# A change to a kernel

A Trainium2 kernel in raw Bass. Each change is traced through the code before it is run; then its result is given, and at the end why.

## The inputs

From the reference program:

~~~python
kernel_name = 'mk_conv_attn_hybrid_d2_conv_nhwc768_r4_8cf580'
~~~

The reference program's inputs, by name, type and shape:

~~~text
x: float32 [4, 16, 16, 192]
L0_conv_in_proj_w: float32 [192, 192]
L0_conv_conv_w: float32 [96, 1, 3, 3]
L0_conv_conv_b: float32 [96]
L0_conv_x_proj_w: float32 [4, 44, 96]
L0_conv_dt_projs_w: float32 [4, 96, 12]
L0_conv_dt_projs_b: float32 [4, 96]
L0_conv_A_logs: float32 [384, 16]
L0_conv_Ds: float32 [384]
L0_conv_out_norm_g: float32 [96]
L0_conv_out_norm_b: float32 [96]
L0_conv_out_proj_w: float32 [192, 96]
L1_attn_w_qkv: float32 [576, 192]
L1_attn_b_qkv: float32 [576]
L1_attn_w_proj: float32 [192, 192]
L1_attn_b_proj: float32 [192]
L1_attn_projection: float32 [64, 16]
L1_ffn_Wq: float32 [192, 192]
L1_ffn_bq: float32 [192]
L1_ffn_Wk: float32 [192, 192]
L1_ffn_bk: float32 [192]
L1_ffn_Wv: float32 [192, 192]
L1_ffn_bv: float32 [192]
L1_ffn_Wr: float32 [192, 12]
L1_ffn_br: float32 [12]
L1_ffn_Wo: float32 [192, 192]
L1_ffn_bo: float32 [192]
L1_ffn_ln_g: float32 [192]
L1_ffn_ln_b: float32 [192]
~~~

## The kernel

This version passes the check below. Parts that the changes do not touch are left out, as marked.

~~~python
from contextlib import ExitStack
import concourse.bass as bass
from concourse import mybir
F32 = mybir.dt.float32
BF16 = mybir.dt.bfloat16
ALU = mybir.AluOpType
ACT = mybir.ActivationFunctionType
AX_X = mybir.AxisListType.X
P = 128
IMAGES, SIDE, CH = 4, 16, 192
L = SIDE * SIDE
HALVES = 2
IMG = IMAGES // HALVES
TOK = IMG * L
TILES = TOK // P
CK = CH // 2
DI, NS, RANK, DIRS = 96, 16, 12, 4
GRP = P // NS
UNITS = DI // GRP
CHUNK = 32
CHUNKS = DI // CHUNK
PER_CHUNK = CHUNK // GRP
XROWS = RANK + 2 * NS
GN_SIZE = CH // 32
HEADS, HD, FEAT, TOPK = 12, 16, 64, 6
HPC = CK // HD
PAIRS = HEADS // 2
KERNEL_EPS = 0.001
RING = 3
SLOTS = 3
STATE_SLOTS = 4
# ... lines 32 to 38 stand in the diff
BESIDE_SECOND = 60
ADD_Y = 3
ACC_ROWS = IMG * (SIDE + 2) - 2
SCANS = HALVES * DIRS
SLOT_COUNT = SCANS * UNITS
FINAL_RING = 8
ATTN_STEPS = (["yT", "yn", "gT", "o", "tn", "tT", "q0", "q1", "q2", "kv00", "kv01", "kv10", "kv11", "cx", "at", "aT",
               "p", "un", "hT", "lg", "cr"])
FFN_STEPS = ["wq", "wk", "wv", "fq", "fk", "fv"] + [f"h{j}" for j in range(TOPK + 2)] + ["cT", "fo", "rn"]
WEIGHT_STEPS = (["w_out", "w_pbd"] + [f"w_qk{i}{rc}{c}" for i in range(2) for rc in range(2) for c in range(2)]
                + ["w_v", "w_proj", "w_f0", "w_f1", "w_f2"])
PE_COST = {"q0": 2.4, "q1": 2.4, "q2": 2.4, "kv00": 2.3, "kv01": 2.3, "kv10": 2.3, "kv11": 2.3, "cx": 3, "at": 3.5, "wq": 2, "wk": 2,
           "wv": 2, "fq": 2.4, "fk": 2.4, "fv": 2, "o": 3, "p": 3, "lg": 4, "h0": 3, "h1": 3.5, "h2": 3.5, "h3": 3.5, "h4": 3.5, "h5": 3.5}
PE_COST_ELSE = 1.5
NO_PRODUCT = {"yn", "tn", "un", "rn", "conv0", "conv1", "silu"}
def side_work():
    beside = [[] for _ in range(SLOT_COUNT)]
    for at, step in ((1, "xh"), (3, "conv0"), (4, "conv1"), (6, "silu"), (8, "z")):
        beside[at].append((step, 1))
    for i, step in enumerate(WEIGHT_STEPS):
        beside[12 + 2 * i].append((step, 0))
    order = [(step, n) for step in ATTN_STEPS + FFN_STEPS for n in (0, 1)]
    first = DIRS * UNITS + 5
    with_costs = [PE_COST.get(step, PE_COST_ELSE) for step, _ in order[:BESIDE_SECOND]]
    done = 0.0
    for u in range(first, SLOT_COUNT):
        while order and done < sum(with_costs) * (u + 1 - first) / (SLOT_COUNT - first) - 1e-6:
            done += PE_COST.get(order[0][0], PE_COST_ELSE)
            beside[u].append(order.pop(0))
    attn = [(step, n) for step in ATTN_STEPS for n in (2, 3)]
    rest = []
    while attn:
        rest += attn[:2] + order[:1]
        attn, order = attn[2:], order[1:]
    rest += order + [(step, n) for step in FFN_STEPS for n in (2, 3)]
    return beside, rest
def products(step, n):
    if step in NO_PRODUCT:
        return []
    if step in WEIGHT_STEPS:
        return [step]
    if step[0] == "h" and step[1:].isdigit():
# ... lines 81 to 97 stand in the diff
    plan, held = {}, [0] * FINAL_RING
    for i, name in enumerate(names):
        at = i % RING if i < early else (i - early) % FINAL_RING
        plan[name] = (i, at, held[at])
        held[at] += 1
    return plan
def hybrid_kernel(nc, x, in_proj_w, conv_w, conv_b, x_proj_w, dt_w, dt_b, A_logs, Ds, norm_g, norm_b, out_proj_w,
                  w_qkv, b_qkv, w_proj, b_proj, projection, Wq, bq, Wk, bk, Wv, bv, Wr, br, Wo, bo, ln_g, ln_b, out):
    ring = ring_plan()
    x_d = x.rearrange("b h w c -> (b h w) c").rearrange("(t p) c -> p t c", p=P)
    out_d = out.rearrange("b h w c -> (b h w) c").rearrange("(t p) c -> p t c", p=P)
    with ExitStack() as ctx:
        ctx.enter_context(nc.allow_non_contiguous_dma(reason="small parameter vectors"))
        def sb(name, shape, dt=F32):
            return ctx.enter_context(nc.sbuf_tensor(name, shape, dt))
        def shared(name, *tenants):
            def words(shape, dt):
                n = 1
                for d in shape[1:]:
                    n *= d
                return n * (2 if dt == BF16 else 4) // 4
            room = sb(name, [P, max(sum(words(*t) for t in tenant) for tenant in tenants)])
            views = []
            for tenant in tenants:
                at = 0
                for shape, dt in tenant:
                    ap = room[0:shape[0], at:at + words(shape, dt)]
                    at += words(shape, dt)
# ... lines 126 to 131 left out
                    views.append(ap)
# ... lines 133 to 160 left out
        a_log = sb("a_log", [P, DIRS * UNITS])
        a_neg = sb("a_neg", [P, DIRS * UNITS])
# ... lines 163 to 175 left out
        inw, xpw, dtw, alog, ze, tn = shared("room_h", [([DI, 2, CH], F32), ([XROWS, DIRS, DI], F32), ([DI, DIRS, RANK], F32),
                                                        ([DIRS * UNITS, P], F32)], [([P, TILES, DI], F32)],
# ... lines 178 to 196 left out
        step2 = sb("step2", [DI, 2, TOK])
        hi = sb("hi", [DI, 2, TOK], BF16)
        mid = sb("mid", [DI, 2, TOK], BF16)
        lo = sb("lo", [DI, 2, TOK], BF16)
# ... lines 201 to 205 left out
        fq.append(xs_room[:, 0, 0, :].rearrange("p (c l) -> p c l", c=2))
# ... lines 207 to 244 left out
        S = {n: sem("s_" + n) for n in (
            "w_in w_xp w_alog w_small w_gb w_qkv w_proj w_ffn w_wo w_bo zeroed const const2 ones ident filled repl small neg_a "
            "gn_turned gn_stats gn_dev gn_var gn_eps gn_rsqrt gn_bias xn padded z_kept gate_e gate_s conv conv_e xs0 xs "
            "a_exp sp_t sp_s sp_l sp_max sp_in sp_exp sp_ln step hi rest mid lo stack bc_step bc_inp decay drive state outp y_mm y_ev y_part "
# ... lines 249 to 257 left out
        beside, rest = side_work()
        def fetched(eng, name):
            eng.wait_ge(S["filled"], ring[name][0] + 1)
        def reuse(eng, name):
            _, at, held = ring[name]
            if held:
                eng.wait_ge(free[at], held)
# ... lines 265 to 272 left out
        def _(sp):
            for h in range(HALVES):
                sp.dma_start(x_tok[:, h * TILES:(h + 1) * TILES, :], x_d[:, h * TILES:(h + 1) * TILES, :]).then_inc(S["x"][h], 16)
            sp.dma_start(inw[:], in_proj_w.rearrange("(o p) c -> p o c", p=DI)).then_inc(S["w_in"], 16)
            sp.dma_start(xpw[:], x_proj_w.rearrange("k r c -> r k c")).then_inc(S["w_xp"], 16)
            sp.dma_start(dtw[:], dt_w.rearrange("k c r -> c k r")).then_inc(S["w_xp"], 16)
            sp.dma_start(alog[:], A_logs.rearrange("(g c) n -> g (c n)", c=GRP)).then_inc(S["w_alog"], 16)
            sp.dma_start(cw[:], conv_w.rearrange("c a y x -> c (a y x)")).then_inc(S["w_small"], 16)
            sp.dma_start(cb[:, 0:1], conv_b.rearrange("(c a) -> c a", a=1)).then_inc(S["w_small"], 16)
            sp.dma_start(dtb[:], dt_b.rearrange("k c -> c k")).then_inc(S["w_small"], 16)
            sp.dma_start(dsk[:], Ds.rearrange("(k c) -> c k", c=DI)).then_inc(S["w_small"], 16)
            sp.dma_start(opw[:], out_proj_w.rearrange("(o p) c -> p o c", p=CK)).then_inc(S["w_in"], 16)
            for i, v in enumerate((norm_g, norm_b)):
                sp.dma_start(gb[:, i, 0:DI], v.rearrange("(a c) -> a c", a=1).to_broadcast([P, DI])).then_inc(S["w_gb"], 16)
            for i, v in enumerate((ln_g, ln_b)):
                sp.dma_start(gb[:, 2 + i, :], v.rearrange("(a c) -> a c", a=1).to_broadcast([P, CH])).then_inc(S["w_gb"], 16)
            sp.dma_start(qkvw[:, :, 0:CH], w_qkv.rearrange("(o p) c -> p o c", p=CK)).then_inc(S["w_qkv"], 16)
            sp.dma_start(qkvw[:, :, CH], b_qkv.rearrange("(o p) -> p o", p=CK)).then_inc(S["w_qkv"], 16)
            sp.dma_start(proj[:], projection).then_inc(S["w_qkv"], 16)
            sp.dma_start(pjw[:, :, 0:CH], w_proj.rearrange("(o p) c -> p o c", p=CK)).then_inc(S["w_proj"], 16)
            sp.dma_start(pjw[:, :, CH], b_proj.rearrange("(o p) -> p o", p=CK)).then_inc(S["w_proj"], 16)
            for i, (w, b) in enumerate(((Wq, bq), (Wk, bk), (Wv, bv))):
                sp.dma_start(fw[:, i, :, :], w.rearrange("(o p) c -> p o c", p=CK)).then_inc(S["w_ffn"], 16)
                sp.dma_start(fT[:, i, :, CH], b.rearrange("(o p) -> p o", p=CK)).then_inc(S["w_ffn"], 16)
            sp.dma_start(wr[0:CK, :, :], Wr.rearrange("(o p) c -> p o c", p=CK)).then_inc(S["w_wo"], 16)
            sp.dma_start(wr[CK:CK + 1, 1, :], br.rearrange("(a c) -> a c", a=1)).then_inc(S["w_wo"], 16)
            sp.dma_start(wo[:], Wo.rearrange("(o p) c -> p o c", p=CK)).then_inc(S["w_wo"], 16)
            for i in range(IMG):
                sp.dma_start(wos[i][CK:CK + 1, :], bo.rearrange("(a c) -> a c", a=1)).then_inc(S["w_bo"], 16)
            for n in range(SCANS):
# ... lines 303 to 309 stand in the diff
            for n in range(IMAGES):
                h, b = n // IMG, n % IMG
                sp.wait_ge(S["fin"], n + 1)
                sp.dma_start(out_d[:, 2 * n:2 * n + 2, :], res[:, 2 * b:2 * b + 2, :]).then_inc(S["outd"][b], 16)
            for b in range(IMG):
                sp.wait_ge(S["outd"][b], 16 * HALVES)
        @block.gpsimd
        def _(pool):
            g = nc.gpsimd
            g.memset(ident[:], 0.0).then_inc(S["zeroed"], 1)
            g.memset(avg6[:], 1.0 / GN_SIZE).then_inc(S["zeroed"], 1)
            g.memset(pmask[:], 1.0).then_inc(S["zeroed"], 1)
            g.memset(band[:], 1.0).then_inc(S["zeroed"], 1)
            g.memset(spread[:], 0.0).then_inc(S["zeroed"], 1)
            g.memset(dmatch[:], 0.0).then_inc(S["zeroed"], 1)
            g.memset(tri[:], 1.0).then_inc(S["zeroed"], 1)
            pool.wait_ge(S["zeroed"], 7)
            g.affine_select(out=ident[:], in_=ident[:], pattern=[[-1, P]], compare_op=ALU.not_equal, fill=1.0,
                            base=0, channel_multiplier=1).then_inc(S["ident"], 1)
            avg = avg6[:].rearrange("p (g e) -> p g e", e=GN_SIZE)
            groups = CK // GN_SIZE
            at = NS * (DI - GRP)
# ... lines 332 to 335 left out
            g.affine_select(out=band[:], in_=band[:], pattern=[[-NS, 2 * DI - GRP]], compare_op=ALU.is_ge,
                            fill=0.0, base=at, channel_multiplier=1).then_inc(S["const"], 1)
# ... lines 338 to 342 left out
            g.affine_select(out=band[:], in_=band[:], pattern=[[NS, 2 * DI - GRP]], compare_op=ALU.is_ge,
                            fill=0.0, base=NS - 1 - at, channel_multiplier=-1).then_inc(S["const"], 1)
# ... lines 345 to 352 left out
            for part in range(3):
                g.affine_select(out=sel_s, in_=sel_s, pattern=[[-GRP, PER_CHUNK], [-1, GRP], [0, NS]],
                                compare_op=ALU.not_equal, fill=1.0, base=-CHUNK * part,
                                channel_multiplier=1).then_inc(S["const2"], 1)
                pool.wait_ge(S["const2"], part + 1)
# ... lines 358 to 360 left out
                g.affine_select(out=dmatch[:, 0:HD], in_=dmatch[:, 0:HD], pattern=[[-1, HD]], compare_op=ALU.not_equal,
                                fill=1.0, base=-HD * i, channel_multiplier=1).then_inc(S["const2"], 1)
                pool.wait_ge(S["const2"], 5 + i)
            for j in range(TOPK):
                g.memset(slot_no[:, j:j + 1], float(j)).then_inc(S["const2"], 1)
            def orders(h):
                pool.wait_ge(S["xs0"], IMG * (h + 1))
                grid = xs[:, h, 0, :].rearrange("p (b y x) -> p b x y", b=IMG, x=SIDE)
                rows = xs[:, h, 0, :].rearrange("p (b l) -> p b l", b=IMG)
                for b in range(IMG):
                    g.tensor_copy(xs[:, h, 1, b * L:(b + 1) * L].rearrange("p (x y) -> p x y", x=SIDE),
                                  grid[:, b, :, :]).then_inc(S["xs"], 1)
                g.tensor_copy(xs[:, h, 2, :].rearrange("p (b l) -> p b l", b=IMG), rows[:, :, ::-1]).then_inc(S["xs"], 1)
                for b in range(IMG):
                    g.tensor_copy(xs[:, h, 3, b * L:(b + 1) * L].rearrange("p (x y) -> p x y", x=SIDE),
                                  grid[:, b, ::-1, ::-1]).then_inc(S["xs"], 1)
            def series(n):
                pool.wait_ge(S["sp_exp"], n + 1)
                if n > 0:
                    pool.wait_ge(S["sp_max"], n)
# ... lines 381 to 392 stand in the diff
                    taken(pool, f"C{n}")
                pool.wait_ge(S["state"], u + 1)
                if u >= SLOTS:
                    pool.wait_ge(S["y_mm"], u - SLOTS + 1)
                g.tensor_tensor(outp[:, u % SLOTS, :], state[:, u % STATE_SLOTS, :], c_rep[:, n % 2, :],
                                ALU.mult).then_inc(S["outp"], 1)
            def side(step, n):
                h, b = n // IMG, n % IMG
                ts = slice(2 * b, 2 * b + 2)
                if step == "silu":
                    orders(n)
                for at, (tag, where) in enumerate((("y", "yT"), ("t", "o"), ("u", "p"), ("r", "fo"))):
                    if step == where:
                        inv_sqrt(rs[:, at, ts], mv[:, at, ts, 1], "eps_" + tag, n + 1, "rsqrt_" + tag)
                if step == "yn":
                    pool.wait_ge(S["norm_y"], 3 * (n + 1))
                    g.tensor_tensor(yn[:, ts, :], yn[:, ts, :], z[:, h, ts, :], ALU.mult).then_inc(S["gate"], 1)
                if step == "cr":
                    taken(pool, f"cr_{n}")
                    if n >= IMG:
                        pool.wait_ge(S["sel"], 4 * (n - 1))
                    for i in range(2):
                        for u, w in ((0, 1), (1, 2)):
                            g.tensor_scalar(hot[:, u, i, b, :], slot_no[:], col[:, 0, i, b:b + 1], col[:, w, i, b:b + 1],
                                            ALU.is_equal, ALU.mult).then_inc(S["hot"], 1)
                    pool.wait_ge(S["hot"], 4 * (n + 1))
                    if n >= IMG:
                        fetched(pool, f"wv_{n - IMG}")
                    for i in range(2):
                        g.tensor_tensor(sel_m[:, b, i, :, :], dmatch[:].unsqueeze(1).to_broadcast([CK, TOPK, 2 * HD]),
                                        hot[:, 0, i, b, :].unsqueeze(2).to_broadcast([CK, TOPK, 2 * HD]), ALU.mult).then_inc(S["sel"], 1)
                        g.tensor_tensor(sel_u[:, b, i, :, :], dmatch[:, 0:HD].unsqueeze(1).to_broadcast([CK, TOPK, HD]),
                                        hot[:, 1, i, b, :].unsqueeze(2).to_broadcast([CK, TOPK, HD]), ALU.mult).then_inc(S["sel"], 1)
                if step == "rn":
                    pool.wait_ge(S["norm_r"], 4 * (n + 1))
# ... lines 428 to 445 stand in the diff
            for item in rest:
                side(*item)
        @block.scalar
        def _(act):
            a = nc.scalar
            def evac(name, *copies):
                fetched(act, name)
                for dst, src in copies:
                    ins = a.copy(dst, src)
                ins.then_inc(freed(name), 1)
            a.preload_act_table_set("natural_log_exp_and_others")
            evac("w_in", (inT[:].rearrange("p a b -> p (a b)"), bank("w_in")[0:CK, 0:2 * CH]))
            src = bank("w_xp")[0:DI, 0:DIRS * XROWS].rearrange("p (k r) -> p k r", k=DIRS)
            evac("w_xp", *[(pre_w[:, k, DI + i * P:DI + (i + 1) * P].rearrange("p (c n) -> p c n", n=NS),
                            src[:, k, RANK + NS * i:RANK + NS * (i + 1)].unsqueeze(1).to_broadcast([DI, GRP, NS]))
                           for i in range(2) for k in range(DIRS)])
            evac("w_dt", (dtT[:].rearrange("p a b -> p (a b)"), bank("w_dt")[0:RANK, 0:DIRS * DI]))
            evac("w_fold", (pre_w[:, :, 0:DI], bank("w_fold")[0:DI, 0:DIRS * DI].rearrange("p (k c) -> p k c", k=DIRS)))
            taken(act, "w_alog")
            a.activation(a_neg[:], a_log[:], ACT.Exp).then_inc(S["a_exp"], 1)
# ... lines 466 to 473 left out
            def front(step, h):
# ... lines 475 to 480 left out
                if step == "z":
                    src = bank(f"z_{h}")[:, 0:TILES * DI].rearrange("p (t c) -> p t c", t=TILES)
                    fetched(act, f"z_{h}")
                    a.copy(z[:, h, :, :], src).then_inc(S["z_kept"], 1)
# ... lines 485 to 500 left out
                    a.activation(sg[:], sg[:], ACT.Exp, scale=-1.0).then_inc(S["conv_e"], 1)
            group_normed(0)
            act.wait_ge(S["const"], 8)
            front("xh", 0)
            front("silu", 0)
            group_normed(1)
            def weights(step):
                if step == "w_out":
                    evac("w_out", (outT[:], bank("w_out")[0:DI, 0:CH]))
                elif step[:4] == "w_qk":
                    i, rc, c = (int(d) for d in step[4:])
                    rows, n = CK + c, HPC * FEAT
                    dst = qw[0:rows, c, rc * n:(rc + 1) * n] if i == 0 else kvw[0:rows, c, rc, 0:n]
                    evac(step, (dst, bank(step)[0:rows, 0:n]))
                elif step in ("w_v", "w_proj"):
                    srcs = bank(step)[:, 0:2 * CH].rearrange("p (c o k) -> p c o k", c=2, o=2)
                    dsts = [kvw[0:CK + c, c, :, HPC * FEAT:] if step == "w_v" else
                            pjT[0:CK + c, c, :].rearrange("p (o k) -> p o k", o=2) for c in range(2)]
                    evac(step, *[(dsts[c], srcs[0:CK + c, c, :, :]) for c in range(2)])
                elif step[:3] == "w_f":
                    evac(step, (fT[:, int(step[3]), :, 0:CH], bank(step)[0:CK, 0:2 * CH].rearrange("p (o k) -> p o k", o=2)))
# ... lines 522 to 528 stand in the diff
                act.wait_ge(S["sp_in"], n + 1)
                if n > 0:
                    act.wait_ge(S["sp_s"], n)
                a.activation(spe[:], spl[:], ACT.Exp).then_inc(S["sp_exp"], 1)
                act.wait_ge(S["sp_exp"], n + 1)
                a.activation(spl[:], spe[:], ACT.Ln, bias=1.0).then_inc(S["sp_ln"], 1)
            def pre_bc(n, which):
                name, dst, gone = (f"B{n}", b_rep, "drive") if which == "B" else (f"C{n}", c_rep, "outp")
                fetched(act, name)
# ... lines 538 to 551 stand in the diff
                    act.wait_ge(S["state"], u - SLOTS + 1)
                at = u % (DIRS * UNITS)
                a.activation(decay[:, u % SLOTS, :, 1:L],
                             step_bc[u % 2][:, :].rearrange("p (b l) -> p b l", b=IMG)[:, :, 1:L],
                             ACT.Exp, scale=a_neg[:, at:at + 1]).then_inc(S["decay"], 1)
            def turned_probs(n, j):
                p, m = n % IMG, n // IMG * TOPK + j
                if m >= 2:
                    fetched(act, f"pv{n - IMG * (j < 2)}{(j - 2) % TOPK}")
                name = f"pt{n}{j}"
                evac(name, (probT[p][:, m % 2, :, :].rearrange("p a b -> p (a b)"), bank(name)[:, :]))
            def exp_scores(n, j):
                p, m = n % IMG, n // IMG * TOPK + j
                name = f"s{n}{j}"
                act.wait_ge(S["prob_bias"][p], m + 1)
                if m >= 2:
                    fetched(act, f"pt{n - IMG * (j < 2)}{(j - 2) % TOPK}")
                    act.wait_ge(S["prob_rec"][p], m - 1)
                for q in range(2):
                    a.activation(prob[p][:, m % 2, q, :], bank(name)[:, q * L:(q + 1) * L], ACT.Exp,
                                 bias=nmaxs[p][:, m % 2, q:q + 1], scale=HD ** -0.5,
                                 accum_out=psum_row[p][:, m % 2, q:q + 1]).then_inc(S["prob"][p] if q == 0 else freed(name), 1)
            def side(step, n):
# ... lines 575 to 593 left out
                elif step[:2] == "kv":
# ... lines 595 to 597 left out
                    a.copy(v1[:, t, j * HPC:(j + 1) * HPC, 0:HD],
                           bank(name)[:, HPC * FEAT:HPC * FEAT + CK].rearrange("p (h d) -> p h d", d=HD)).then_inc(freed(name), 1)
                elif step == "cx":
                    fetched(act, name)
                    src = bank(name)[:, 0:PAIRS * 2 * (HD + 1)].rearrange("p (i d) -> p i d", i=PAIRS)
                    a.copy(cbd[0:FEAT, b, :, 0:HD + 1], src[0:FEAT, :, 0:HD + 1]).then_inc(S["ctx_lo"], 1)
                    a.copy(cbd[FEAT:P, b, :, HD + 1:], src[FEAT:P, :, HD + 1:]).then_inc(freed(name), 1)
# ... lines 605 to 610 left out
                elif step == "wv":
                    src = bank(name)
                    if n == 0:
                        act.wait_ge(S["w_bo"], 16 * IMG)
                    evac(name, (wsv[p][0:CK, 0, :], src[0:CK, 0:CK]), (wsv[p][0:CK + 1, 1, :], src[0:CK + 1, CK:2 * CK]),
                         (wos[p][0:CK, :], src[0:CK, CH:2 * CH]))
                elif step in ("fq", "fk"):
                    dst = (fq if step == "fq" else fk)[p]
                    evac(name, (dst[:, 0, :], bank(name)[:, 0:L]), (dst[0:64, 1, :], bank(name)[0:64, L:2 * L]))
                elif step == "fv":
                    evac(name, (fv[p][:].rearrange("p a b -> p (a b)"), bank(name)[:, 0:2 * CK]))
                elif step[0] == "h":
                    j = int(step[1:])
                    if 0 < j <= TOPK:
                        turned_probs(n, j - 1)
                    if j < TOPK:
                        exp_scores(n, j)
                elif step == "cT":
                    evac(name, (cT[p][0:CK, :], bank(name)[0:CK, 0:L]))
            pre_raw(0)
            pre_softplus(0)
# ... lines 632 to 659 stand in the diff
        def _(dve):
            v = nc.vector
            v.memset(decay[:], 0.0).then_inc(S["ones"], 1)
            v.memset(tT[CK:CK + 1, :, :], 1.0).then_inc(S["ones"], 1)
            for i in range(IMG):
                v.memset(cT[i][CK:CK + 1, :], 1.0).then_inc(S["ones"], 1)
            v.memset(v1[:, :, :, HD:HD + 1], 1.0).then_inc(S["ones"], 1)
            v.memset(cbd[:], 0.0).then_inc(S["ones"], 1)
            v.memset(rin[CK:CK + 1, :, :], float(L)).then_inc(S["ones"], 1)
            for i in range(4):
                h, c = i // 2, i % 2
                dve.wait_ge(S["gn_turned"], i + 1)
                for b in range(IMG):
                    v.bn_stats(gst[:, c * IMAGES + h * IMG + b, :], gn_banks[i][0:CK, b * L:(b + 1) * L]).then_inc(S["gn_stats"], 1)
            dve.wait_ge(S["gn_stats"], 8)
            for s in range(8):
                v.bn_aggr(gmv[:, s, :], gst[:, s, :]).then_inc(S["gn_stats"], 1)
            fetched(dve, "w_alog")
            v.tensor_scalar(a_log[:], bank("w_alog")[:, 0:DIRS * UNITS], LOG_MAX, None, ALU.min).then_inc(freed("w_alog"), 1)
            fetched(dve, "gm")
            dve.wait_ge(S["gn_stats"], 16)
            v.tensor_copy(gmean[:], bank("gm")[0:CK, 0:8]).then_inc(freed("gm"), 1)
            taken(dve, "gm")
            v.tensor_tensor(gdv[:], gmv[:, :, 0], gmean[:], ALU.subtract).then_inc(S["gn_dev"], 1)
# ... lines 684 to 728 left out
                                           pmask[:].rearrange("p a b -> p (a b)"), ALU.mult, ALU.mult).then_inc(freed("w_pbd"), 1)
            front("conv0", 0)
            front("conv1", 0)
            dve.wait_ge(S["a_exp"], 1)
            v.tensor_scalar(a_neg[:], a_neg[:], -1.0, None, ALU.mult).then_inc(S["neg_a"], 1)
            front("silu", 0)
            def pre_clip(n):
                taken(dve, f"d{n}")
                v.tensor_scalar(spl[:], step2[:, 0, :], SOFTPLUS_LINEAR, None, ALU.min).then_inc(S["sp_in"], 1)
            def pre_ln(n):
                dve.wait_ge(S["sp_ln"], n + 1)
                v.scalar_tensor_tensor(spl[:], spe[:], SERIES_BELOW, spl[:], ALU.is_ge, ALU.mult).then_inc(S["sp_l"], 1)
            def pre_max(n):
                dve.wait_ge(S["sp_l"], 2 * n + 1)
                v.tensor_tensor(step2[:, 0, :], step2[:, 0, :], spl[:], ALU.max).then_inc(S["sp_l"], 1)
                dve.wait_ge(S["sp_l"], 2 * n + 2)
                dve.wait_ge(S["sp_s"], n + 1)
                v.tensor_tensor(step2[:, 0, :], step2[:, 0, :], sps[:], ALU.max).then_inc(S["sp_max"], 1)
            def pre_inp(n):
                h, k = n // DIRS, n % DIRS
                dve.wait_ge(S["sp_max"], n + 1)
# ... lines 750 to 755 stand in the diff
                    taken(dve, f"B{n}")
                if u >= STATE_SLOTS:
                    dve.wait_ge(S["outp"], u - STATE_SLOTS + 1)
                dve.wait_ge(S["bc_inp"], u + 1)
                v.tensor_tensor(drive[:, u % STATE_SLOTS, :], b_rep[:, n % 2, :], inp_bc[u % 2][:, :],
                                ALU.mult).then_inc(S["drive"], 1)
            def scan(u):
                dve.wait_ge(S["drive"], u + 1)
                dve.wait_ge(S["decay"], u + 1)
                v.tensor_tensor_scan(state[:, u % STATE_SLOTS, :], decay[:, u % SLOTS, :, :].rearrange("p b l -> p (b l)"),
                                     drive[:, u % STATE_SLOTS, :], 0.0, ALU.mult, ALU.add).then_inc(S["state"], 1)
            def add_y(n):
                h, k = n // DIRS, n % DIRS
                dve.wait_ge(S["y_mm"], UNITS * (n + 1))
                rows = y_sum[:].rearrange("p (b l) -> p b l", b=IMG)
                turned = y_sum[:].rearrange("p (b y x) -> p b x y", b=IMG, x=SIDE)
                if n > 0:
                    dve.wait_ge(S["y_ev"], n)
                if k == 0:
                    dve.wait_ge(S["small"], 1)
                    if h:
                        fetched(dve, f"yT_{IMG * h - 1}")
                    v.scalar_tensor_tensor(y_sum[:], xs[:, h, 0, :], dsum[:, 0:1], y_acc[0:DI, :],
                                           ALU.mult, ALU.add).then_inc(S["y_ev"], 1)
                elif k == 2:
                    v.tensor_tensor(rows, rows, y_acc[0:DI, :].rearrange("p (b l) -> p b l", b=IMG)[:, :, ::-1],
                                    ALU.add).then_inc(S["y_ev"], 1)
                else:
                    for b in range(IMG):
                        src = y_acc[0:DI, b * L:(b + 1) * L].rearrange("p (x y) -> p x y", x=SIDE)
                        if k == 3:
                            src = src[:, ::-1, ::-1]
                        v.tensor_tensor(turned[:, b, :, :], turned[:, b, :, :], src, ALU.add).then_inc(S["y_ev" if b else "y_part"], 1)
# ... lines 789 to 797 left out
            def normed(n, i, dst, src_of, tag):
                b = n % IMG
                dve.wait_ge(S["rsqrt_" + tag], n + 1)
                for t in range(2):
                    v.tensor_scalar(dst[:, 2 * b + t, :], src_of(t), mv[:, i, 2 * b + t, 0:1], rs[:, i, 2 * b + t:2 * b + t + 1],
                                    ALU.subtract, ALU.mult).then_inc(S["norm_" + tag], 1)
            def normed_affine(n, i, dst, src_of, tag, gain, bias, product=None):
# ... lines 805 to 808 left out
                for t in range(2):
                    v.scalar_tensor_tensor(dst[:, 2 * b + t, :], src_of(t), mv[:, i, 2 * b + t, 0:1], gain, ALU.subtract,
# ... lines 811 to 821 left out
            def route(n):
# ... lines 823 to 845 left out
                v.tensor_tensor(val_[:, 1, :], msum_, lg_, ALU.subtract).then_inc(S["vals"], 1)
# ... lines 847 to 868 left out
            def side(step, n):
# ... lines 870 to 899 left out
                elif step == "at":
# ... lines 901 to 916 left out
                    fetched(dve, name)
                    if n >= IMG:
                        dve.wait_ge(S["hot"], 4 * (n - 1))
                    v.tensor_copy(col[:, :, :, b], bank(name)[0:CK, 0:6].rearrange("p (u i) -> p u i", u=3)).then_inc(freed(name), 1)
                elif step[0] == "h" and step != "hT":
                    j = int(step[1:])
                    if 0 < j <= TOPK:
                        sum_reciprocal(n, j - 1)
                    if j > 1:
                        weighted(n, j - 2)
                    if j < TOPK:
                        row_max(n, j)
                elif step == "fo":
                    if h:
                        dve.wait_ge(S["outd"][b], 16 * h)
                    residual(res[:, ts, :], hn[:, ts, :], name)
                    statistics(n, 3, lambda t: res[:, 2 * b + t, :], "r", 1e-12)
                elif step == "rn":
                    normed_affine(n, 3, res, lambda t: res[:, 2 * b + t, :], "r", gb[:, 2, :], gb[:, 3, :])
            pre_clip(0)
# ... lines 937 to 954 stand in the diff
            add_y(SCANS - 1)
            for item in rest:
                side(*item)
        @block.tensor
        def _(pe):
            t_ = nc.tensor
            idn = ident[:]
            def begin(name):
                reuse(pe, name)
                return bank(name)
            def done(ins):
                ins.then_inc(S["filled"], 1)
            pe.wait_ge(S["ident"], 1)
            for i in range(4):
                h, c = i // 2, i % 2
                if c == 0:
                    pe.wait_ge(S["x"][h], 16)
                for t in range(TILES):
                    ins = t_.transpose(gn_banks[i][0:CK, t * P:(t + 1) * P], x_tok[:, h * TILES + t, c * CK:(c + 1) * CK], idn)
                ins.then_inc(S["gn_turned"], 1)
            b_ = begin("w_in")
# ... lines 976 to 996 left out
            done(t_.transpose(b_[:, 0:DIRS * UNITS], alog[:], ident[0:DIRS * UNITS, 0:DIRS * UNITS]))
# ... lines 998 to 1005 left out
            def front(step, h):
# ... lines 1007 to 1011 left out
                else:
                    for t in range(TILES):
                        for c in range(2):
                            at = h * TOK + t * P
                            ins = t_.matmul(b_[:, t * DI:(t + 1) * DI], xnT[:, c, at:at + P], inT[:, c, DI:2 * DI],
# ... lines 1017 to 1047 left out
            def pre(n, parts="dBC"):
                h, k = n // DIRS, n % DIRS
                if k == 0:
                    pe.wait_ge(S["xs0"], IMG * (h + 1))
                else:
                    pe.wait_ge(S["xs"], 5 * (h + 1))
                for part in parts:
                    at, m = {"d": (0, DI), "B": (DI, P), "C": (DI + P, P)}[part]
                    b_ = begin(f"{part}{n}")
                    done(t_.matmul(b_[0:m, :], pre_w[:, k, at:at + m], xs[:, h, k, :], start=True, stop=True))
            def spread_out(u):
                n, g12 = u // UNITS, u % UNITS
                j, q = g12 // PER_CHUNK, g12 % PER_CHUNK
                if g12 == 0:
# ... lines 1062 to 1070 left out
            def sum_states(u):
                n, g12 = u // UNITS, u % UNITS
                pe.wait_ge(S["outp"], u + 1)
                if g12 == 0 and n > 0:
                    pe.wait_ge(S["y_ev"], n)
                at = DI - GRP - GRP * g12
                t_.matmul(y_acc[0:DI, :], band[:, at:at + DI], outp[:, u % SLOTS, :],
                          start=(g12 == 0), stop=(g12 == UNITS - 1)).then_inc(S["y_mm"], 1)
# ... lines 1079 to 1108 left out
            def side(step, n):
# ... lines 1110 to 1156 left out
                elif step[:2] == "kv":
                    at, j, w = at0 + int(step[2]) * P, int(step[3]), HPC * FEAT + CK
                    for c in range(2):
                        ins = t_.matmul(b_[:, 0:w], tT[0:CK + c, c, at:at + P], kvw[0:CK + c, c, j, :], start=(c == 0), stop=(c == 1))
# ... lines 1161 to 1171 left out
                elif step == "at":
                    taken(pe, f"cx_{n}")
                    w = 2 * (HD + 1)
                    for t in range(2):
                        for i in range(PAIRS):
                            at = (t * PAIRS + i) * w
                            ins = t_.matmul(b_[:, at:at + w], qp[:, i, at0 + t * P:at0 + (t + 1) * P], cbd[:, b, i, :],
# ... lines 1179 to 1224 left out
                elif step in ("fq", "fk"):
                    wi = int(step == "fk")
                    taken(pe, f"w{step[1]}_{n}")
                    for lo_, m, at in ((0, P, 0), (P, 64, L)):
                        for c in range(2):
                            ins = t_.matmul(b_[0:m, at:at + L], wsel[p][0:CK + c, wi, c, lo_:lo_ + m],
# ... lines 1231 to 1236 left out
                            ins = t_.matmul(b_[:, t * CK:(t + 1) * CK], hT[0:CK + c, c, at0 + t * P:at0 + (t + 1) * P],
                                            wsv[p][0:CK + c, c, :], start=(c == 0), stop=(c == 1))
                    done(ins)
                    for w in "qkv":
                        taken(pe, f"f{w}_{n}")
                elif step == "cT":
                    for j in range(TOPK):
                        taken(pe, f"pv{n}{j}")
                    for q in range(2):
                        ins = t_.transpose(b_[0:CK, q * P:(q + 1) * P], cx[p][:, q, :], idn)
                    done(ins)
                elif step == "fo":
                    taken(pe, f"cT_{n}")
                    for q in range(2):
                        ins = t_.matmul(b_[:, q * CH:(q + 1) * CH], cT[p][:, q * P:(q + 1) * P], wos[p][:], start=True, stop=True)
                    done(ins)
            front("xh", 0)
            front("z", 0)
            pre(0)
            pe.wait_ge(S["const2"], CONST2)
            pe.wait_ge(S["ones"], ONES)
# ... lines 1258 to 1274 stand in the diff
            for item in rest:
                side(*item)
_INS = ["x"] + ["L0_conv_" + n for n in ("in_proj_w", "conv_w", "conv_b", "x_proj_w", "dt_projs_w", "dt_projs_b", "A_logs",
                                         "Ds", "out_norm_g", "out_norm_b", "out_proj_w")]
_INS += ["L1_attn_" + n for n in ("w_qkv", "b_qkv", "w_proj", "b_proj", "projection")]
_INS += ["L1_ffn_" + n for n in ("Wq", "bq", "Wk", "bk", "Wv", "bv", "Wr", "br", "Wo", "bo", "ln_g", "ln_b")]
_OUTS = [((4, 16, 16, 192), "float32")]
def kernel(**inputs):
    import numpy as _np
    import concourse.bacc as _bacc
    from concourse import mybir as _mybir
    from concourse.bass_utils import run_bass_kernel_spmd as _run
    nc = _bacc.Bacc("TRN2", target_bir_lowering=False, num_devices=1)
    arrays, args = {}, []
    for name in _INS:
        a = _np.ascontiguousarray(inputs[name])
        arrays[f"in_{name}_dram"] = a
        args.append(nc.dram_tensor(f"in_{name}_dram", a.shape, _mybir.dt.from_np(a.dtype), kind="ExternalInput").ap())
    for i, (shape, dtype) in enumerate(_OUTS):
        dt = _mybir.dt.from_np(_np.dtype(dtype))
        args.append(nc.dram_tensor(f"out_{i}_dram", shape, dt, kind="ExternalOutput").ap())
# ... lines 1296 to 1299 left out
~~~

## The check

Each version is built for the chip and then run in the instruction-level simulator with its race detector on. The run must end, and the outputs must be finite and agree with the reference within bounds. A version can fail by a data race, a semaphore race, a deadlock, NaN or inf, wrong values, a read of memory that it has not written, or a refusal by the build. The simulator fills memory that was never written with NaN and refuses most reads of bytes that still belong to an earlier tile.

## Change 1, to the kernel above

~~~diff
--- before.py
+++ after.py
@@ -32,7 +32,14 @@
 Y_LAG = 3
 SOFTPLUS_LINEAR = 40.0
 SERIES_BELOW = 0.0025
-PRE_RAW, PRE_CLIP, PRE_LN, PRE_MAX, PRE_INP, PRE_HI, PRE_MID, PRE_B, PRE_C = 0, 1, 2, 4, 5, 6, 7, 5, 8
+PRE_RAW, PRE_CLIP, PRE_LN, PRE_SERIES, PRE_MAX = -3, -2, -1, -1, 0
+PRE_INP = 1
+PRE_HI = (1, 2)
+PRE_REST = (2, 4)
+PRE_MID = (3, 5)
+PRE_LO = (4, 6)
+PRE_B = 6
+PRE_C = 8
 LOG_MAX = 82.0
 CONST2 = 3 + 1 + HPC + TOPK
 ONES = 7
@@ -81,17 +88,22 @@
         j = int(step[1:])
         return [f"pt{n}{j - 1}"] * (0 < j <= TOPK) + [f"pv{n}{j - 2}"] * (j > 1) + [f"s{n}{j}"] * (j < TOPK)
     return [f"{step}_{n}"]
-def pre_at(u):
-    return u // UNITS + 1, u % UNITS
+def preparing(u, at):
+    n = (u - at) // UNITS + 1
+    if u == 0 and at < 0:
+        return 1
+    return n if (u - at) % UNITS == 0 and 1 <= n < SCANS and (at >= 0 or n > 1) else None
 def ring_plan():
     beside, rest = side_work()
     names = ["w_in", "w_xp", "w_dt", "w_fold", "w_alog", "gm", "gv", "xh_0", "z_0", "d0", "B0", "C0"]
     for u in range(SLOT_COUNT):
-        n, g12 = pre_at(u)
+        if preparing(u, PRE_RAW):
+            names.append(f"d{preparing(u, PRE_RAW)}")
         for item in beside[u]:
             names += products(*item)
-        if n < SCANS:
-            names += [f"d{n}"] * (g12 == PRE_RAW) + [f"B{n}"] * (g12 == PRE_B) + [f"C{n}"] * (g12 == PRE_C)
+        for part, at in (("B", PRE_B), ("C", PRE_C)):
+            if preparing(u, at):
+                names.append(f"{part}{preparing(u, at)}")
     early = len(names)
     for item in rest:
         names += products(*item)
@@ -303,7 +315,7 @@
                 if n >= 2:
                     sp.wait_ge(S["bc_inp"], UNITS * (n - 1))
                 for part, (src, s) in enumerate(((hi, "hi"), (mid, "mid"), (lo, "lo"))):
-                    sp.wait_ge(S[s], n + 1)
+                    sp.wait_ge(S[s], 2 * (n + 1))
                     for j in range(CHUNKS):
                         sp.dma_start(stack[CHUNK * part:CHUNK * (part + 1), n % 2, j, :],
                                      src[CHUNK * j:CHUNK * (j + 1), :, :]).then_inc(S["stack"], 16)
@@ -381,12 +393,9 @@
                 g.tensor_scalar(sps[:], spe[:], -0.5, 1.0, ALU.mult, ALU.add).then_inc(S["sp_t"], 1)
                 pool.wait_ge(S["sp_t"], n + 1)
                 g.tensor_tensor(sps[:], sps[:], spe[:], ALU.mult).then_inc(S["sp_s"], 1)
-            def left_of_hi(n):
-                pool.wait_ge(S["hi"], n + 1)
-                g.tensor_tensor(step2[:], step2[:], hi[:], ALU.subtract).then_inc(S["rest"], 1)
-            def left_of_mid(n):
-                pool.wait_ge(S["mid"], n + 1)
-                g.tensor_tensor(lo[:], step2[:], mid[:], ALU.subtract).then_inc(S["lo"], 1)
+            def left_of_mid(n, i):
+                pool.wait_ge(S["mid"], 2 * n + i + 1)
+                g.tensor_tensor(lo[:, i, :], step2[:, i, :], mid[:, i, :], ALU.subtract).then_inc(S["lo"], 1)
             def weigh(u):
                 n, g12 = u // UNITS, u % UNITS
                 if g12 == 0:
@@ -428,18 +437,16 @@
                     g.tensor_tensor(res[:, ts, :], res[:, ts, :], x_tok[:, 2 * n:2 * n + 2, :], ALU.add).then_inc(S["fin"], 1)
             orders(0)
             series(0)
-            left_of_hi(0)
-            left_of_mid(0)
+            left_of_mid(0, 0)
+            left_of_mid(0, 1)
             for u in range(SLOT_COUNT):
-                n, g12 = pre_at(u)
                 if u > 0:
                     weigh(u - 1)
-                if n < SCANS and g12 == PRE_LN:
-                    series(n)
-                if n < SCANS and g12 == PRE_HI:
-                    left_of_hi(n)
-                if n < SCANS and g12 == PRE_MID:
-                    left_of_mid(n)
+                if preparing(u, PRE_SERIES):
+                    series(preparing(u, PRE_SERIES))
+                for i in range(2):
+                    if preparing(u, PRE_LO[i]):
+                        left_of_mid(preparing(u, PRE_LO[i]), i)
                 for item in beside[u]:
                     side(*item)
             weigh(SLOT_COUNT - 1)
@@ -522,7 +529,7 @@
             def pre_raw(n):
                 fetched(act, f"d{n}")
                 if n > 0:
-                    act.wait_ge(S["lo"], n)
+                    act.wait_ge(S["lo"], 2 * n)
                 a.activation(step2[:, 0, :], bank(f"d{n}")[0:DI, :], ACT.Identity,
                              bias=dtb[:, n % DIRS:n % DIRS + 1]).then_inc(freed(f"d{n}"), 1)
             def pre_softplus(n):
@@ -538,14 +545,14 @@
                 if n >= 2:
                     act.wait_ge(S[gone], UNITS * (n - 1))
                 a.copy(dst[:, n % 2, :], bank(name)[:, :]).then_inc(freed(name), 1)
-            def pre_hi(n):
-                act.wait_ge(S["step"], n + 1)
+            def pre_hi(n, i):
+                act.wait_ge(S["step"] if i else S["sp_max"], n + 1)
                 if n > 0:
                     act.wait_ge(S["stack"], 16 * 9 * n)
-                a.copy(hi[:], step2[:]).then_inc(S["hi"], 1)
-            def pre_mid(n):
-                act.wait_ge(S["rest"], n + 1)
-                a.copy(mid[:], step2[:]).then_inc(S["mid"], 1)
+                a.copy(hi[:, i, :], step2[:, i, :]).then_inc(S["hi"], 1)
+            def pre_mid(n, i):
+                act.wait_ge(S["rest"], 2 * n + i + 1)
+                a.copy(mid[:, i, :], step2[:, i, :]).then_inc(S["mid"], 1)
             def expo(u):
                 act.wait_ge(S["bc_step"], u + 1)
                 if u >= SLOTS:
@@ -632,28 +639,29 @@
             front("z", 0)
             pre_bc(0, "B")
             pre_bc(0, "C")
-            pre_hi(0)
-            pre_mid(0)
+            for i in range(2):
+                pre_hi(0, i)
+            for i in range(2):
+                pre_mid(0, i)
             act.wait_ge(S["neg_a"], 1)
             act.wait_ge(S["ones"], ONES)
             for u in range(SLOT_COUNT):
-                n, g12 = pre_at(u)
                 expo(u)
-                if n < SCANS:
-                    if g12 == PRE_CLIP:
-                        pre_softplus(n)
-                    if g12 == PRE_HI:
-                        pre_hi(n)
-                    if g12 == PRE_MID:
-                        pre_mid(n)
+                if preparing(u, PRE_RAW):
+                    pre_raw(preparing(u, PRE_RAW))
+                if preparing(u, PRE_CLIP):
+                    pre_softplus(preparing(u, PRE_CLIP))
+                for i in range(2):
+                    if preparing(u, PRE_HI[i]):
+                        pre_hi(preparing(u, PRE_HI[i]), i)
+                    if preparing(u, PRE_MID[i]):
+                        pre_mid(preparing(u, PRE_MID[i]), i)
                 for item in beside[u]:
                     side(*item)
-                if n < SCANS and g12 == PRE_RAW:
-                    pre_raw(n)
-                if n < SCANS and g12 == PRE_B:
-                    pre_bc(n, "B")
-                if n < SCANS and g12 == PRE_C:
-                    pre_bc(n, "C")
+                if preparing(u, PRE_B):
+                    pre_bc(preparing(u, PRE_B), "B")
+                if preparing(u, PRE_C):
+                    pre_bc(preparing(u, PRE_C), "C")
             for item in rest:
                 side(*item)
         @block.vector
@@ -750,6 +758,9 @@
                 if k > 0:
                     dve.wait_ge(S["xs"], 5 * (h + 1))
                 v.tensor_tensor(step2[:, 1, :], step2[:, 0, :], xs[:, h, k, :], ALU.mult).then_inc(S["step"], 1)
+            def left_of_hi(n, i):
+                dve.wait_ge(S["hi"], 2 * n + i + 1)
+                v.tensor_tensor(step2[:, i, :], step2[:, i, :], hi[:, i, :], ALU.subtract).then_inc(S["rest"], 1)
             def drive_of(u):
                 n = u // UNITS
                 if u % UNITS == 0:
@@ -937,18 +948,21 @@
             pre_ln(0)
             pre_max(0)
             pre_inp(0)
+            left_of_hi(0, 0)
+            left_of_hi(0, 1)
             front("z", 0)
             for u in range(SLOT_COUNT):
-                n, g12 = pre_at(u)
-                if g12 == ADD_Y and u > UNITS:
-                    add_y(n - 2)
+                if u % UNITS == ADD_Y and u > UNITS:
+                    add_y(u // UNITS - 1)
                 drive_of(u)
                 if u > 0:
                     scan(u - 1)
-                if n < SCANS:
-                    for at, part in ((PRE_CLIP, pre_clip), (PRE_LN, pre_ln), (PRE_MAX, pre_max), (PRE_INP, pre_inp)):
-                        if g12 == at:
-                            part(n)
+                for at, part in ((PRE_CLIP, pre_clip), (PRE_LN, pre_ln), (PRE_MAX, pre_max), (PRE_INP, pre_inp)):
+                    if preparing(u, at):
+                        part(preparing(u, at))
+                for i in range(2):
+                    if preparing(u, PRE_REST[i]):
+                        left_of_hi(preparing(u, PRE_REST[i]), i)
                 for item in beside[u]:
                     side(*item)
             scan(SLOT_COUNT - 1)
@@ -1258,17 +1272,17 @@
             pe.wait_ge(S["xn"], 8)
             spread_out(0)
             for u in range(SLOT_COUNT):
-                n, g12 = pre_at(u)
                 if u + 1 < SLOT_COUNT:
                     spread_out(u + 1)
                 if u >= Y_LAG:
                     sum_states(u - Y_LAG)
+                if preparing(u, PRE_RAW):
+                    pre(preparing(u, PRE_RAW), "d")
                 for item in beside[u]:
                     side(*item)
-                if n < SCANS:
-                    for part, at in (("d", PRE_RAW), ("B", PRE_B), ("C", PRE_C)):
-                        if g12 == at:
-                            pre(n, part)
+                for part, at in (("B", PRE_B), ("C", PRE_C)):
+                    if preparing(u, at):
+                        pre(preparing(u, at), part)
             for u in range(SLOT_COUNT - Y_LAG, SLOT_COUNT):
                 sum_states(u)
             pe.wait_ge(S["y_ev"], SCANS)
~~~

### Trace

1. The hunks, in order.
   - Constants: the prep stages get new offsets. HI, REST, MID and LO become pairs, one per half `i` of `step2`.
   - `preparing` replaces `pre_at`. `ring_plan` names `d` before the side products of a slot, and B and C after them.
   - SP waits `2 * (n + 1)` on `hi`, `mid`, `lo`.
   - Pool loses `left_of_hi`; `left_of_mid` is split by half.
   - ACT: `pre_raw` waits `lo >= 2n`; `pre_hi` and `pre_mid` are split; the loop is reordered.
   - DVE gains `left_of_hi(n, i)` in the prologue and the loop; the `add_y` test is rewritten.
   - PE: `pre(…, "d")` goes before the side items, B and C after.

2. `preparing`, with UNITS = 96/8 = 12, SCANS = 8, SLOT_COUNT = 96.
   - For `at = -3`: u=0 gives 1 by the special case. u=9 gives 12//12+1 = 2. u=69 gives 7. u=81 gives 8, which is refused.
   - `at = -2` gives n=2 at u=10, and `at = -1` at u=11.
   - `at = 0` gives n=1 at u=0, n=2 at u=12, n=7 at u=72. u=84 gives 8, refused.
   - `at = 6` and `at = 8` give B and C of n=1 at u=6 and 8, of n=7 at u=78 and 80.
   - Each n from 1 to 7 appears once per stage, never as 0, so the truth tests hold. Scan 7 starts at u=84, after its last stage.
   - `add_y`: formerly `n - 2 = u//12 + 1 - 2`, now `u // UNITS - 1`. These are equal.

3. Does PE's product order equal the ring plan? `fetched` relies on the position. Plan per slot: d, beside products, B, C. PE per slot: `pre(…, "d")`, `side(*item)`, then B, C. They match. The prologue names are unchanged. The number of early names is unchanged (seven each of d, B, C), so `early` and the final ring keep their phase. d1 has index 12, bank 0 of RING 3; the previous holder, `d0` at index 9, is freed by `pre_raw(0)`. ACT consumes in the same order: `pre_raw`, side, B, C.

4. Slot u=0 puts many stages together. Can they block each other?
   - PE: `spread_out(1)`, then d1, needing `xs >= 5`, given by Pool's `orders(0)` before its loop.
   - ACT: `expo(0)`, then `pre_raw(1)` waiting `lo >= 2`. Pool gives 2 through `left_of_mid(0, 0)` and `(0, 1)` before its loop.
   - DVE: `drive_of(0)`, `pre_clip(1)` after d1 is taken, so `sp_in` = 2. ACT then does Exp (`sp_s >= 1` from `series(0)`), `sp_exp` = 2, and Ln, `sp_ln` = 2.
   - Pool's `series(1)` waits `sp_exp >= 2`, `sp_max >= 1`, and gives `sp_s` = 2. DVE's `pre_ln(1)` and `pre_max(1)` then pass with `sp_l` 3 and 4.
   No cycle.

5. Prologue: DVE now holds `left_of_hi(0, 0)` before `front("z", 0)`, waiting for ACT's `pre_hi(0, 0)`, which follows ACT's own `front("z", 0)`. Does ACT's z step wait on DVE's z step? The printed part waits only `fetched(act, f"z_{h}")` and increments `z_kept`. The remainder, and DVE's z step, are left out, so this remains an open risk rather than a finding. The rest of the chain runs: hi 1, 2; rest 1, 2; mid 1, 2; lo 1, 2.

6. A middle trip, n=2.
   - u=9: PE d2; ACT `pre_raw(2)` waits `lo >= 4`, met by Pool at u=4 and u=6.
   - u=10: DVE clip, ACT Exp and Ln. u=11: Pool series and DVE `pre_ln`. u=12: DVE `pre_max`, `sp_max` = 3.
   - u=13: ACT `pre_hi(2, 0)` waits `sp_max >= 3` and `stack >= 288`; DVE `pre_inp`, `step` = 3.
   - u=14: ACT `pre_hi(2, 1)`; DVE rest waits `hi >= 5`. u=15: ACT mid waits `rest >= 5`. u=16: DVE rest waits `hi >= 6`; Pool lo waits `mid >= 5`. u=17: mid, `rest >= 6`. u=18: lo, `mid >= 6`.
   Each cross-engine wait refers to an earlier slot, or to an item ahead of the side work in the same slot. SP then needs hi, mid, lo >= 6 and `bc_inp >= 12`, and PE first needs stack 2 for `spread_out(24)`, issued at u=23.
   `stack` counts 3 parts × 3 chunks × 16 = 144 per n, so 288 means every DMA of n=0 and 1 has landed. No stall.

7. Can a doubled count be met by the wrong increment? `hi` and `mid` come only from ACT, `rest` only from DVE, `lo` only from Pool, each half 0 then half 1. The Trainium skill's PSUM page gives these engines strict FIFO queues. `lo >= 2n` is the full total of increments up to n-1, so it needs both halves whatever their completion order. SP's `2 * (n + 1)` is likewise a full total. The next `hi` increment needs `stack >= 144(n+1)`, which SP posts only afterwards, so no overrun exists.

8. Hazards on `step2`.
   - `left_of_hi(n, 0)` overwrites half 0 in place. `pre_inp(n)` must read the undiminished half 0 first. DVE issues INP at offset 1 and REST at offset 2; in the prologue `pre_inp(0)` precedes it. The value order is right.
   - Yet `hi >= 2n+1` follows `sp_max`, not `step`, so this write-after-read has only DVE's queue between the two. Is that enough? The Trainium skill's VectorE page reports stale data for read-after-write without a semaphore; here an earlier read meets a later write on a strict FIFO engine. The later write also waits for ACT's whole copy. No adverse order is shown.
   - `left_of_hi(n, 1)` reads half 1, written by `pre_inp`: ordered through `step`, `pre_hi(n, 1)`, `hi >= 2n+2`.
   - `pre_raw(n+1)` overwrites half 0 after `lo >= 2(n+1)`, whose chain covers mid, rest, hi and `step`. `pre_inp(n+1)` overwrites half 1 after the same chain, through `taken(d)` and `sp_max`.

9. Hazards on `hi`, `mid`, `lo`. `pre_hi` of either half waits for all previous stack DMAs. `pre_mid` follows through `rest`, `left_of_mid` through `mid`. Before `left_of_hi` subtracts half `i`, ACT has finished reading it, by `hi >= 2n+i+1`. Each read half is written first.

10. `spl`, `spe`, `sps`: `pre_clip(n)` follows `taken(d{n})`, which follows `lo >= 2n`, hence both `pre_max(n-1)` reads. Exp keeps `sp_s >= n`, and `sps` is rewritten only after `sp_max >= n`. These closures survive the earlier timing.

11. B and C. `b_rep[:, n % 2]` for n=2 is written at u=18 after `drive >= 12`, reached at u=11, and read from u=24. `c_rep` is written at u=20 after `outp >= 12`, reached by Pool at u=12. Both close.

12. Legality of the new operands: DVE `tensor_tensor` takes fp32 `step2` and bf16 `hi`, both [96, 512] in SBUF from the tensors' partition 0, output fp32 SBUF. Pool still touches SBUF only. No allocation grows.

13. Forecast: a pass. The riskiest new access is `left_of_hi(n, 0)` writing `step2[:, 0, :]` that `pre_inp(n)` reads; only DVE order lies between the two. The remaining risks are the unprinted z step in the prologue, which could make a deadlock, and a detector stricter than engine order.

Verdict before the run: it passes the check (chance of passing: 82 in 100).

### Result

The version passed the check.

## Why change 1 passed

A near version deadlocked:

~~~text
DeadlockException: Deadlock detected!
simulate(): machine quiescent with 43 timeline(s) still parked — deadlock:
  core 0 I-1757: parked on SemWait { wait: SyncWait { sync_type: semaphore, id: 204, ant_name: Some("s_free0"), wait_mode: sem_ge_imm, wait_value: Some(5), wait_reg: None }, receive_overhead_ns: 7 }
  core 0 I-278: parked on SemWait { wait: SyncWait { sync_type: semaphore, id: 141, ant_name: Some("s_sp_exp"), wait_mode: sem_ge_imm, wait_value: Some(2), wait_reg: None }, receive_overhead_ns: 8 }
[cut]
~~~

From that version to this one:

~~~diff
--- before.py
+++ after.py
@@ -98,7 +98,9 @@
     names = ["w_in", "w_xp", "w_dt", "w_fold", "w_alog", "gm", "gv", "xh_0", "z_0", "d0", "B0", "C0"]
     for u in range(SLOT_COUNT):
+        if preparing(u, PRE_RAW):
+            names.append(f"d{preparing(u, PRE_RAW)}")
         for item in beside[u]:
             names += products(*item)
-        for part, at in (("d", PRE_RAW), ("B", PRE_B), ("C", PRE_C)):
+        for part, at in (("B", PRE_B), ("C", PRE_C)):
             if preparing(u, at):
                 names.append(f"{part}{preparing(u, at)}")
@@ -646,4 +648,6 @@
             for u in range(SLOT_COUNT):
                 expo(u)
+                if preparing(u, PRE_RAW):
+                    pre_raw(preparing(u, PRE_RAW))
                 if preparing(u, PRE_CLIP):
                     pre_softplus(preparing(u, PRE_CLIP))
@@ -655,6 +659,4 @@
                 for item in beside[u]:
                     side(*item)
-                if preparing(u, PRE_RAW):
-                    pre_raw(preparing(u, PRE_RAW))
                 if preparing(u, PRE_B):
                     pre_bc(preparing(u, PRE_B), "B")
@@ -1275,7 +1277,9 @@
                 if u >= Y_LAG:
                     sum_states(u - Y_LAG)
+                if preparing(u, PRE_RAW):
+                    pre(preparing(u, PRE_RAW), "d")
                 for item in beside[u]:
                     side(*item)
-                for part, at in (("d", PRE_RAW), ("B", PRE_B), ("C", PRE_C)):
+                for part, at in (("B", PRE_B), ("C", PRE_C)):
                     if preparing(u, at):
                         pre(preparing(u, at), part)
~~~

The easiest place to break is slot u=0. There `preparing` returns 1 for every negative offset (`if u == 0 and at < 0:`), so raw, clip, LN and series of scan 1 share one slot.

On ACT, `pre_softplus(1)` first waits `act.wait_ge(S["sp_in"], n + 1)`, that is 2. DVE's `pre_clip(1)` gives that only after `taken(dve, f"d{n}")`, and d1 is freed by ACT's own `pre_raw(1)`. So `pre_raw(preparing(u, PRE_RAW))` must stand before `pre_softplus(preparing(u, PRE_CLIP))`. In the passing version it stands directly ahead of it.

The near version issued `pre_raw` after the side items, behind `pre_softplus`. ACT then waits for DVE, and DVE for a later ACT instruction.

The message fits. d1 has ring index 12, the fifth tenant of bank 0 (0, 3, 6, 9, 12), so `s_free0` needs 5: likely DVE's `taken` of d1, though PE's reuse of bank 0 by index 15 needs the same 5. `s_sp_exp` at 2 is likely Pool's `series(1)`, starved because ACT never reached its Exp. The message names no engines, and the body of `taken` is left out.

The deciding rule comes from the code, with the Trainium skill's strict FIFO for ScalarE. From n=2 on, raw and clip fall in different slots (9 and 10), so only u=0 is exposed.

The trace in hindsight. Step 4 decided it: it ran ACT at u=0 as `expo(0)`, then `pre_raw(1)`, then the Exp, and closed the cycle the near version fell into. It did not say that swapping `pre_raw` and `pre_softplus` would deadlock, and step 13 ranked `left_of_hi(n, 0)` above this place. Step 5 rested on the left-out z step; the pass settles that doubt, since the prologue ends. The pass also shows that the simulator's detector did not report the DVE write after read of step 8, not that it takes DVE's queue as an order; for the chip it settles nothing.

To carry over. When software-pipeline stages are moved and the first trip folds several into one slot, run that slot on each engine and check that a stage issued earlier does not wait, through another engine, on a later stage of the same queue.
